# A change to a kernel

A Trainium2 kernel in Tile for eight cores. Each change is traced through the code before it is run; then its result is given, and at the end why.

## The inputs

From the reference program:

~~~python
kernel_name = 'mk_flamingo_gated_d1_seqx_r4_378b94'
~~~

The reference program's inputs, by name, type and shape, before any split over the cores:

~~~text
x: bfloat16 [16, 256, 256]
ctx_1024: bfloat16 [16, 256, 256]
g_xattn: bfloat16 [1]
g_ffn: bfloat16 [1]
L0_xattn_gamma_media: bfloat16 [256]
L0_xattn_beta_media: bfloat16 [256]
L0_xattn_gamma_lat: bfloat16 [256]
L0_xattn_beta_lat: bfloat16 [256]
L0_xattn_Wq: bfloat16 [256, 1024]
L0_xattn_bq: bfloat16 [1024]
L0_xattn_Wkv: bfloat16 [256, 2048]
L0_xattn_bkv: bfloat16 [2048]
L0_xattn_Wo: bfloat16 [1024, 256]
L0_xattn_bo: bfloat16 [256]
L0_ffn_Wg: bfloat16 [256, 8]
L0_ffn_bg: bfloat16 [8]
L0_ffn_W1: bfloat16 [8, 256, 1024]
L0_ffn_b1: bfloat16 [8, 1024]
L0_ffn_W2: bfloat16 [8, 1024, 256]
L0_ffn_b2: bfloat16 [8, 256]
~~~

## The kernel

This version passes the check below.

~~~python
import numpy as np
from concourse import bass, mybir
from concourse.libnrt import PhysicalAddress, get_dma_mask_from_physical, logical_to_physical_core_id
AF = mybir.ActivationFunctionType
OP = mybir.AluOpType
AX = mybir.AxisListType
BF = mybir.dt.bfloat16
F32 = mybir.dt.float32
F16 = mybir.dt.float16
I32 = mybir.dt.int32
EN = mybir.EngineType
EPS = 1e-5
RMAX = 1e18
H, DH, D, INNER, E, F = 8, 128, 256, 1024, 8, 1024
def input_shard_spec():
    s = (("core_a", "core_b", "hbm"), None, None)
    return {"x": s, "ctx_1024": s}
def kernel(tc, ins, outs):
    nc = tc.nc
    ins = {k: v[(slice(None),) * len(v.shape)] for k, v in ins.items()}
    out = outs[0][:, :, :]
    consts_np = np.concatenate([np.eye(128), np.triu(np.ones((128, 128)), 1),
                                np.tile(np.arange(8), (128, 1))], axis=1).astype(np.float32)
    consts_d = nc.inline_tensor(consts_np, name="consts_c")
    iota1_d = nc.inline_tensor(np.tile(np.arange(1, 513, dtype=np.float16), (128, 1)), name="iota1_c")
    with (
        tc.sbuf_pool(name="const", bufs=1) as cp,
        tc.sbuf_pool(name="work", bufs=2) as wp,
        tc.psum_pool(name="ps", bufs=3) as ps,
        tc.manual_schedule(),
    ):
        Kern(tc, nc, ins, out, cp, wp, ps, consts_d, iota1_d).run()
class Kern:
    def __init__(self, tc, nc, ins, out, cp, wp, ps, consts_d, iota1_d):
        self.tc, self.nc, self.ins, self.out = tc, nc, ins, out
        self.cp, self.wp, self.ps = cp, wp, ps
        self.consts_d, self.iota1_d = consts_d, iota1_d
        self.only = None
        self.side = []
    def big(self):
        return self.ps.tile([128, 2, 256], F32, name="st", tag="st")
    def od(self):
        return self.ps.tile([128, 512], F32, name="od", tag="od", bufs=2)
    def mm(self, shape, dt=F32):
        if self.only is not None:
            v = self.only[:, 0:int(np.prod(shape[1:]))]
            return v.rearrange("p (a c) -> p a c", a=shape[1]) if len(shape) == 3 else v
        return self.ps.tile(shape, dt, name="mm", tag="mm")
    def load(self):
        nc, cp, ins = self.nc, self.cp, self.ins
        sp, act, pool = nc.sync, nc.scalar, nc.gpsimd
        self.xt = [cp.tile([128, 2, D], BF, name=f"xt{b}") for b in range(2)]
        self.ct = [cp.tile([128, 2, D], BF, name=f"ct{b}") for b in range(2)]
        xv = ins["x"].rearrange("b (n p) d -> b p n d", p=128)
        cv = ins["ctx_1024"].rearrange("b (n p) d -> b p n d", p=128)
        sp.dma_start(out=self.xt[0][:], in_=xv[0])
        act.dma_start(out=self.ct[0][:], in_=cv[0])
        consts = cp.tile([128, 264], F32, name="consts")
        sp.dma_start(out=consts[:], in_=self.consts_d[:])
        self.ident, self.tri, self.iota8 = consts[:, 0:128], consts[:, 128:256], consts[:, 256:264]
        rowsA = cp.tile([128, 128], BF, name="rowsA")
        rowsB = cp.tile([128, 128], BF, name="rowsB")
        nc.vector.memset(rowsA[:], 0.0)
        pool.memset(rowsB[:], 0.0)
        self.R = {}
        r0 = 0
        for nm, n, eng in (("L0_xattn_gamma_media", 2, act), ("L0_xattn_beta_media", 2, pool), ("L0_xattn_gamma_lat", 2, act),
                           ("L0_xattn_beta_lat", 2, pool), ("L0_xattn_bq", 8, act)):
            eng.dma_start(out=rowsA[r0:r0 + n, :], in_=ins[nm].rearrange("(n p) -> n p", p=128))
            self.R[nm] = (0, r0)
            r0 += n
        r0 = 0
        for nm, n in (("L0_ffn_b1", 64), ("L0_ffn_b2", 16), ("L0_xattn_bkv", 16)):
            src = ins[nm]
            src = src.flatten() if len(src.shape) > 1 else src
            pool.dma_start(out=rowsB[r0:r0 + n, :], in_=src.rearrange("(n p) -> n p", p=128))
            self.R[nm] = (1, r0)
            r0 += n
        self.rows = (rowsA, rowsB)
        self.wkv = cp.tile([128, 2, 2 * INNER], BF, name="wkv")
        wkv = ins["L0_xattn_Wkv"].rearrange("(k p) n -> p k n", p=128)
        self.wq = cp.tile([128, 2, INNER], BF, name="wq")
        wq = ins["L0_xattn_Wq"].rearrange("(k p) n -> p k n", p=128)
        sp.dma_start(out=self.wkv[:, :, 0:INNER], in_=wkv[:, :, 0:INNER])
        act.dma_start(out=self.wq[:], in_=wq)
        sp.dma_start(out=self.wkv[:, :, INNER:2 * INNER], in_=wkv[:, :, INNER:2 * INNER])
        sp.dma_start(out=self.xt[1][:], in_=xv[1])
        sp.dma_start(out=self.ct[1][:], in_=cv[1])
        self.wo = cp.tile([128, 8, D], BF, name="wo")
        sp.dma_start(out=self.wo[:], in_=ins["L0_xattn_Wo"].rearrange("(k p) n -> p k n", p=128))
        ga = cp.tile([128, 2], BF, name="ga")
        for i, nm in enumerate(("g_xattn", "g_ffn")):
            sp.dma_start(out=ga[:, i:i + 1], in_=ins[nm].rearrange("(o n) -> o n", o=1).broadcast_to([128, 1]))
        self.bob = cp.tile([128, D], BF, name="bob")
        sp.dma_start(out=self.bob[:], in_=ins["L0_xattn_bo"].rearrange("(o n) -> o n", o=1).broadcast_to([128, D]))
        bg = cp.tile([128, E], BF, name="bg")
        sp.dma_start(out=bg[:], in_=ins["L0_ffn_bg"].rearrange("(o n) -> o n", o=1).broadcast_to([128, E]))
        wg = cp.tile([128, 2, E], BF, name="wg")
        sp.dma_start(out=wg[:], in_=ins["L0_ffn_Wg"].rearrange("(k p) n -> p k n", p=128))
        self.iota1 = cp.tile([128, 512], F16, name="iota1")
        sp.dma_start(out=self.iota1[:], in_=self.iota1_d[:])
        self.w1 = [cp.tile([128, 2, F], BF, name=f"w1_{e}") for e in range(E)]
        self.w2 = [cp.tile([128, 8, D], BF, name=f"w2_{e}") for e in range(E)]
        self.identb = cp.tile([128, 128], BF, name="identb")
        pool.tensor_copy(self.identb[:], self.ident)
        self.trib = cp.tile([128, 128], BF, name="trib")
        pool.tensor_copy(self.trib[:], self.tri)
        self.onesb = cp.tile([128, 128], BF, name="onesb")
        pool.memset(self.onesb[:], 1.0)
        self.wgf = cp.tile([128, 2, E], F32, name="wgf")
        pool.tensor_scalar(self.wgf[:], wg[:], 1.0 / (1.0 + 1e-6), None, OP.mult)
        self.wg = wg
        self.mx = [cp.tile([128, 2, 8], F32, name=f"mx{b}") for b in range(2)]
        self.OH = [cp.tile([128, 2, 2, E], F32, name=f"OH{b}") for b in range(2)]
        self.base = [cp.tile([128, E], F32, name=f"base{b}") for b in range(2)]
        self.bgf = cp.tile([128, E], F32, name="bgf")
        pool.tensor_scalar(self.bgf[:], bg[:], 1.0 / (1.0 + 1e-6), None, OP.mult)
        nc.scalar.preload_act_table_set("natural_log_exp_and_others")
        self.ga = ga
        self.tg = cp.tile([128, 2], F32, name="tg")
        self.cols = [cp.tile([128, 128], F32, name=f"cols{t}") for t in range(2)]
        self.kvT = cp.tile([128, 2, 1024], BF, name="kvT")
        self.vv = cp.tile([128, 8, INNER], BF, name="vv", tag="share")
        self.oT = cp.tile([128, H, 512], BF, name="oT")
        self.xr = cp.tile([128, 4, D], F32, name="xr")
        self.x2 = cp.tile([128, 4, D], F32, name="x2")
        self.yT = [cp.tile([128, 2, 768], BF, name=f"yT{b}") for b in range(2)]
        self.ye = [cp.tile([128, 2, 256], BF, name=f"ye{b}") for b in range(2)]
        self.xnb = [cp.tile([128, 2, D], BF, name=f"xnb{b}") for b in range(2)]
        self.pos1 = [cp.tile([128, 2, E], F32, name=f"pos1_{b}") for b in range(2)]
        self.ci = [cp.tile([128, 16], I32, name=f"ci{b}") for b in range(2)]
        self.bad = [cp.tile([128, 1], I32, name=f"bad{b}") for b in range(2)]
        self.rc = [cp.tile([128, 16], F32, name=f"rc{b}") for b in range(2)]
        self.pw = [[cp.tile([128, 2, 2], F32, name=f"{nm}{b}") for nm in ("w12", "s12")] for b in range(2)]
        self.passes = [(b, e) for b in range(2) for e in range(E)]
        self.regs, self.sr, self.P_, self.xs, self.hT = {}, {}, {}, {}, {}
        self.q, self.k, self.S_, self.PT_, self.O_, self.T_ = {}, {}, {}, {}, {}, {}
    def load_expert(self, i):
        e = i // 2
        w, src = (self.w2[e], "L0_ffn_W2") if i % 2 else (self.w1[e], "L0_ffn_W1")
        self.nc.sync.dma_start(out=w[:], in_=self.ins[src][e].rearrange("(k p) n -> p k n", p=128))
    def col(self, nm, i, n=1):
        t, r0 = self.R[nm]
        return self.cols[t][:, r0 + i:r0 + i + n]
    def front_rest(self):
        yield from self.ln_steps(1)
        yield from self.bo_fold()
        yield from self.center_gate()
    def gap(self, n):
        for _ in range(n):
            yield
    def spawn(self, g):
        if self.only is None:
            self.side.append(g)
        else:
            for _ in g:
                pass
    def tick(self, n=1):
        for _ in range(n):
            while self.side:
                g = self.side.pop(0)
                try:
                    next(g)
                    self.side.append(g)
                    break
                except StopIteration:
                    pass
    def drain(self):
        while self.side:
            self.tick()
    def make_cols(self, t):
        nc = self.nc
        pc = self.mm([128, 128], BF)
        nc.tensor.transpose(pc[:], self.rows[t][:], self.identb[:])
        nc.vector.tensor_copy(self.cols[t][:], pc[:])
    def make_tg(self):
        nc, tg = self.nc, self.tg
        nc.scalar.activation(tg[:], self.ga[:], AF.Exp, scale=2.0)
        nc.vector.tensor_scalar(tg[:], tg[:], 1.0, None, OP.add)
        nc.vector.reciprocal(tg[:], tg[:])
        nc.vector.tensor_scalar(tg[:], tg[:], -2.0, 1.0, OP.mult, OP.add)
    def bo_fold(self):
        nc = self.nc
        bvb = self.wp.tile([128, 8, 128], BF, name="bvb", tag="ys")
        nc.gpsimd.tensor_copy(bvb[:], self.col("L0_xattn_bkv", 8, 8)[:, :, None].broadcast_to([128, 8, 128]))
        yield
        p = self.mm([128, D])
        for h in range(H):
            nc.tensor.matmul(p[:], bvb[:, h, :], self.wo[:, h, :], start=h == 0, stop=h == 7)
        t = self.wp.tile([128, D], F32, name="tbo", tag="r", bufs=6)
        nc.vector.tensor_tensor(t[:], p[:], self.bob[:], OP.add)
        yield
        for n in range(4):
            nc.vector.scalar_tensor_tensor(self.xr[:, n, :], t[:], self.tg[:, 0:1], self.xt[n // 2][:, n % 2, :], OP.mult, OP.add)
            if n % 2:
                yield
    def center_gate(self):
        nc = self.nc
        p = self.mm([128, E])
        for k in range(2):
            nc.tensor.matmul(p[:], self.onesb[:], self.wg[:, k, :], start=k == 0, stop=k == 1)
        nc.vector.scalar_tensor_tensor(self.wgf[:], p[:, None, :].broadcast_to([128, 2, E]), -1.0 / D / (1.0 + 1e-6), self.wgf[:],
                                       OP.mult, OP.add)
        yield
    def ln_steps(self, b):
        nc, wp = self.nc, self.wp
        srcs = [(self.xt[b], 0), (self.xt[b], 1), (self.ct[b], 0), (self.ct[b], 1)]
        mv = wp.tile([128, 4, 2], F32, name="mv4")
        for i, (t, n) in enumerate(srcs):
            st = wp.tile([128, 6], F32, name="st6", bufs=4)
            nc.vector.bn_stats(st[:], t[:, n, :])
            yield
            nc.vector.bn_aggr(mv[:, i, :], st[:])
            yield
        rs = wp.tile([128, 4], F32, name="rs4")
        nc.vector.tensor_scalar(rs[:, 0:2], mv[:, 0:2, 1], 1.0 + EPS, EPS * EPS, OP.mult, OP.add)
        yield
        nc.vector.tensor_scalar(rs[:, 2:4], mv[:, 2:4, 1], EPS, None, OP.add)
        yield
        nc.scalar.activation(rs[:], rs[:], AF.Ln)
        nc.scalar.activation(rs[:], rs[:], AF.Exp, scale=-0.5)
        yield
        xh = wp.tile([128, 4, D], BF, name="xh", tag="xn", bufs=1)
        for i, (t, n) in enumerate(srcs):
            nc.vector.tensor_scalar(xh[:, i, :], t[:, n, :], mv[:, i, 0:1], rs[:, i:i + 1], OP.subtract, OP.mult)
            yield
        pt = self.mm([128, 2, 2, 256], BF)
        for w, nm in enumerate(("lat", "media")):
            for k in range(2):
                for i in range(2):
                    nc.tensor.transpose(pt[:, w, k, i * 128:(i + 1) * 128], xh[:, 2 * w + i, k * 128:(k + 1) * 128], self.identb[:])
        for w, nm in enumerate(("lat", "media")):
            for k in range(2):
                o = b * 512 + (256 if nm == "lat" else 0)
                nc.vector.tensor_scalar(self.kvT[:, k, o:o + 256], pt[:, w, k, :], self.col(f"L0_xattn_gamma_{nm}", k),
                                        self.col(f"L0_xattn_beta_{nm}", k), OP.mult, OP.add)
                yield
    def proj_v(self, b, jt, c):
        nc = self.nc
        p = self.mm([128, 512])
        o = b * 512 + jt * 128
        for k in range(2):
            nc.tensor.matmul(p[:], self.kvT[:, k, o:o + 128], self.wkv[:, k, INNER + c * 512:INNER + (c + 1) * 512],
                             start=k == 0, stop=k == 1)
        dst = self.vv[:, 4 * b + jt, c * 512:(c + 1) * 512]
        if jt % 2 == 0 or (b and c):
            nc.scalar.copy(dst, p[:])
        else:
            nc.vector.tensor_copy(dst, p[:])
        self.tick()
    def kproj(self, u):
        nc = self.nc
        b, h = divmod(u, 8)
        k_ = self.wp.tile([128, 512], BF, name="k", bufs=4)
        p = self.mm([128, 512])
        for k in range(2):
            nc.tensor.matmul(p[:], self.wkv[:, k, h * 128:(h + 1) * 128], self.kvT[:, k, b * 512:(b + 1) * 512],
                             start=k == 0, stop=k == 1)
        nc.vector.tensor_copy(k_[:], p[:])
        self.k[u] = k_
        self.tick(3)
    def qproj(self, u):
        nc = self.nc
        b, h = divmod(u, 8)
        q = self.wp.tile([128, 256], BF, name="q", bufs=4)
        p = self.mm([128, 512])
        for k in range(2):
            nc.tensor.matmul(p[:, 0:256], self.wq[:, k, h * 128:(h + 1) * 128], self.kvT[:, k, b * 512 + 256:(b + 1) * 512],
                             start=k == 0, stop=k == 1)
        nc.scalar.activation(q[:], p[:, 0:256], AF.Identity, bias=self.col("L0_xattn_bq", h))
        self.q[u] = q
    def score(self, u, hf):
        nc = self.nc
        q, k_ = self.q[u], self.k[u]
        if hf == 0:
            self.PT_[u] = self.wp.tile([128, 4, 256], BF, name="PT", bufs=4)
        PT = self.PT_[u]
        s = self.big()
        for j in range(2):
            jt = 2 * hf + j
            nc.tensor.matmul(s[:, j, :], k_[:, jt * 128:(jt + 1) * 128], q[:], start=True, stop=True)
        nc.scalar.activation(PT[:, 2 * hf:2 * hf + 2, :], s[:], AF.Exp, scale=DH ** -0.5)
    def add1(self, u):
        t1 = self.wp.tile([128, 2, 256], BF, name="t1", bufs=2)
        PT = self.PT_[u]
        (self.nc.gpsimd if u < 14 else self.nc.vector).tensor_tensor(t1[:], PT[:, 0:2, :], PT[:, 2:4, :], OP.add)
        self.T_[u] = t1
    def add2(self, u):
        t1 = self.T_.pop(u)
        t2 = self.wp.tile([128, 256], BF, name="t2", bufs=2)
        self.nc.vector.tensor_tensor(t2[:], t1[:, 0, :], t1[:, 1, :], OP.add)
        self.S_[u] = t2
        self.tick(2)
    def av(self, u):
        nc = self.nc
        b, h = divmod(u, 8)
        PT, t2 = self.PT_.pop(u), self.S_.pop(u)
        o = self.od()
        nc.tensor.matmul(o[:, 256:512], self.onesb[:], t2[:], start=True, stop=True)
        for j in range(4):
            nc.tensor.matmul(o[:, 0:256], self.vv[:, 4 * b + j, h * 128:(h + 1) * 128], PT[:, j, :], start=j == 0, stop=j == 3)
        r = self.wp.tile([128, 256], F32, name="r", tag="r", bufs=6)
        nc.scalar.activation(r[:], o[:, 256:512], AF.Ln)
        self.O_[u] = (o, r)
        self.tick(2)
    def rexp(self, u):
        b, h = divmod(u, 8)
        r = self.O_[u][1]
        self.nc.scalar.activation(r[:], r[:], AF.Exp, scale=-1.0)
        self.nc.sync.dma_start(out=self.rc[b][16 * h:16 * h + 16, :], in_=r[0:1, :])
    def norm(self, u):
        b, h = divmod(u, 8)
        o, r = self.O_.pop(u)
        self.nc.vector.tensor_tensor(self.oT[:, h, b * 256:(b + 1) * 256], o[:, 0:256], r[:], OP.mult)
        self.tick(2)
    def project_out(self, n):
        nc = self.nc
        p = self.mm([128, D])
        for h in range(H):
            nc.tensor.matmul(p[:], self.oT[:, h, n * 128:(n + 1) * 128], self.wo[:, h, :], start=h == 0, stop=h == 7)
        nc.vector.scalar_tensor_tensor(self.x2[:, n, :], p[:], self.tg[:, 0:1], self.xr[:, n, :], OP.mult, OP.add)
    def newton(self, rs, v):
        nc, wp = self.nc, self.wp
        nc.vector.tensor_scalar(rs[:].bitcast(I32), v[:].bitcast(I32), -0.5, 1597463007.0, OP.mult, OP.add)
        yield
        nt = wp.tile([128, 2], F32, name="nt2")
        for _ in range(3):
            nc.vector.scalar_tensor_tensor(nt[:], rs[:], -0.5, rs[:], OP.mult, OP.mult)
            yield
            nc.vector.tensor_tensor(nt[:], nt[:], v[:], OP.mult)
            yield
            nc.vector.scalar_tensor_tensor(rs[:], nt[:], 1.5, rs[:], OP.add, OP.mult)
            yield
    def route(self, b):
        nc, wp = self.nc, self.wp
        x2 = self.x2
        mv = wp.tile([128, 2, 2], F32, name="mv2")
        t = self.mm([128, 2, 256])
        for i in range(2):
            st = wp.tile([128, 6], F32, name="st6", bufs=4)
            nc.vector.bn_stats(st[:], x2[:, 2 * b + i, :])
            yield
            for k in range(2):
                nc.tensor.transpose(t[:, k, i * 128:(i + 1) * 128], x2[:, 2 * b + i, k * 128:(k + 1) * 128], self.ident)
            nc.vector.bn_aggr(mv[:, i, :], st[:])
            yield
        xT = wp.tile([128, 2, 256], F32, name="xT", bufs=1)
        nc.scalar.copy(xT[:], t[:])
        v = wp.tile([128, 2], F32, name="ve2")
        nc.vector.tensor_scalar(v[:], mv[:, :, 1], EPS, None, OP.add)
        yield
        rs = wp.tile([128, 2], F32, name="rs2")
        if b == 0:
            nc.scalar.activation(rs[:], v[:], AF.Ln)
            yield from self.gap(2)
            nc.scalar.activation(rs[:], rs[:], AF.Exp, scale=-0.5)
            yield from self.gap(2)
        else:
            yield from self.newton(rs, v)
        g = self.mm([128, 2, E])
        for i in range(2):
            for k in range(2):
                nc.tensor.matmul(g[:, i, :], xT[:, k, i * 128:(i + 1) * 128], self.wgf[:, k, :], start=k == 0, stop=k == 1)
        gs = wp.tile([128, 2, E], F32, name="gs")
        for i in range(2):
            nc.vector.scalar_tensor_tensor(gs[:, i, :], g[:, i, :], rs[:, i:i + 1], self.bgf[:], OP.mult, OP.add)
            yield
        mx, OH, base = self.mx[b], self.OH[b], self.base[b]
        ix = wp.tile([128, 2, 8], mybir.dt.uint32, name="ix")
        for i in range(2):
            nc.vector.max(mx[:, i, :], gs[:, i, :])
            yield
        for i in range(2):
            nc.vector.max_index(ix[:, i, :], mx[:, i, :], gs[:, i, :])
            yield
        ixf = wp.tile([128, 2, 2], F32, name="ixf")
        nc.vector.tensor_copy(ixf[:], ix[:, :, 0:2])
        yield
        nc.vector.tensor_tensor(OH[:], self.iota8[:, None, None, :].broadcast_to([128, 2, 2, E]),
                                ixf[:, :, :, None].broadcast_to([128, 2, 2, E]), OP.is_equal)
        yield
        M = wp.tile([128, 2, E], BF, name="M")
        nc.vector.tensor_tensor(M[:], OH[:, :, 0, :], OH[:, :, 1, :], OP.add)
        yield
        for i in range(2):
            nc.vector.tensor_scalar(self.xnb[b][:, i, :], x2[:, 2 * b + i, :], mv[:, i, 0:1], rs[:, i:i + 1], OP.subtract, OP.mult)
            yield
        C = self.mm([128, 3, E])
        for i in range(2):
            nc.tensor.matmul(C[:, 2, :], self.onesb[:], M[:, i, :], start=i == 0, stop=i == 1)
        nc.tensor.matmul(C[:, 0, :], self.trib[:], M[:, 0, :], start=True, stop=True)
        nc.tensor.matmul(C[:, 1, :], self.onesb[:], M[:, 0, :], start=True, stop=False)
        nc.tensor.matmul(C[:, 1, :], self.trib[:], M[:, 1, :], start=False, stop=True)
        ci = self.ci[b]
        N = wp.tile([128, E], F32, name="N")
        nc.vector.tensor_copy(N[:], C[:, 2, :])
        yield
        nc.vector.tensor_scalar(ci[:, 0:E], C[:, 2, :], 1.0, None, OP.max)
        yield
        inc = wp.tile([128, E], F32, name="inc")
        nc.vector.tensor_tensor_scan(inc[:], self.onesb[:, 0:E], N[:], 0.0, OP.mult, OP.add)
        yield
        nc.vector.scalar_tensor_tensor(self.pos1[b][:], C[:, 0:2, :], 1.0, M[:], OP.add, OP.mult)
        yield
        nc.vector.tensor_tensor(ci[:, 8:16], inc[:], N[:], OP.subtract)
        yield
        nc.vector.tensor_tensor(base[:], inc[:], N[:], OP.subtract)
        yield
    def pairs(self, b):
        nc, wp = self.nc, self.wp
        mx, OH, base = self.mx[b], self.OH[b], self.base[b]
        dw = wp.tile([128, 2], F32, name="dw")
        nc.vector.tensor_tensor(dw[:], mx[:, :, 0], mx[:, :, 1], OP.subtract)
        yield
        w12 = self.pw[b][0]
        nc.scalar.activation(dw[:], dw[:], AF.Tanh, scale=0.5)
        sl = wp.tile([128, 2, E], F32, name="sl")
        nc.vector.tensor_tensor(sl[:], self.pos1[b][:], base[:, None, :].broadcast_to([128, 2, E]), OP.add)
        yield
        nc.vector.tensor_scalar(w12[:, :, 0], dw[:], 0.5, 0.5, OP.mult, OP.add)
        yield
        so = wp.tile([128, 2, 2, E], F32, name="so")
        nc.vector.tensor_tensor(so[:], OH[:], sl[:, :, None, :].broadcast_to([128, 2, 2, E]), OP.mult)
        yield
        nc.vector.tensor_scalar(w12[:, :, 1], dw[:], -0.5, 0.5, OP.mult, OP.add)
        yield
        nc.vector.tensor_reduce(self.pw[b][1][:], so[:], AX.X, OP.add)
        yield
        nc.vector.tensor_scalar(w12[:], w12[:], self.tg[:, 1:2], None, OP.mult)
        yield
    def check_denominators(self, b):
        nc, wp = self.nc, self.wp
        good = wp.tile([128, 2, 16], F32, name="good")
        nc.vector.tensor_scalar(good[:, 0, :], self.rc[b][:], RMAX, None, OP.is_le)
        yield
        nc.vector.tensor_scalar(good[:, 1, :], self.rc[b][:], 1.0 / RMAX, None, OP.is_ge)
        yield
        nc.vector.tensor_tensor(good[:, 0, :], good[:, 0, :], good[:, 1, :], OP.mult)
        yield
        gsum = wp.tile([128, 1], F32, name="gsum")
        nc.vector.tensor_reduce(gsum[:], good[:, 0, :], AX.X, OP.add)
        yield
        gb = wp.tile([128, 1], BF, name="gb")
        nc.vector.tensor_copy(gb[:], gsum[:])
        yield
        p = self.mm([128, 1])
        nc.tensor.matmul(p[:], self.onesb[:], gb[:], start=True, stop=True)
        nc.vector.tensor_scalar(self.bad[b][:], p[:], 2047.5, None, OP.is_lt)
        yield
    def make_Pw(self, pw):
        nc, wp = self.nc, self.wp
        w12, s12 = pw
        Ps = wp.tile([128, 2, 512], BF, name="Ps")
        for i in range(2):
            Pw = wp.tile([128, 2, 512], BF, name="Pw", bufs=1)
            for c in range(2):
                nc.gpsimd.tensor_scalar(Pw[:, c, :], self.iota1[:], s12[:, i, c:c + 1], w12[:, i, c:c + 1], OP.is_equal, OP.mult)
            nc.gpsimd.tensor_tensor(Ps[:, i, :], Pw[:, 0, :], Pw[:, 1, :], OP.add)
        return Ps
    def load_regs(self, b):
        nc = self.nc
        _, vals = nc.values_load_multi_w_load_instructions(
            self.ci[b][0:1, 0:E], engines=[EN.PE, EN.Activation, EN.DVE], min_val=1, max_val=256,
            skip_runtime_bounds_check_because="counts over 256 tokens, clamped to at least 1")
        _, bases = nc.values_load_multi_w_load_instructions(
            self.ci[b][0:1, E:2 * E], engines=[EN.DVE], min_val=0, max_val=512,
            skip_runtime_bounds_check_because="exclusive sums of counts that add up to 512")
        return vals, bases
    def moves(self, j):
        nc = self.nc
        b, e = self.passes[j]
        n = self.regs[b][0][e]
        par = 2 * (j % 4)
        r = {}
        one, two, same = [(1, n)], [(1, n), (256, 2)], [(0, n)]
        for nm, eng, shapes in (("pe", nc.tensor, (one, same)), ("a", nc.scalar, (one, two)), ("v", nc.vector, (one, two))):
            r[nm], r[nm + "2"] = eng.shape_register(par), eng.shape_register(par + 1)
            eng.move_shape([r[nm], r[nm + "2"]], list(shapes))
        return r
    def safe_softmax(self, b):
        nc, wp = self.nc, self.wp
        scale = DH ** -0.5
        self.only = self.ps.tile([128, 512], F32, name="mm", tag="mm")
        pt = self.ps.tile([128, 4, 256], BF, name="st", tag="st")
        o = self.od()
        q = wp.tile([128, 256], BF, name="q", bufs=4)
        k_ = wp.tile([128, 512], BF, name="k", bufs=4)
        P = wp.tile([128, 2, 256], BF, name="Pf", tag="t1")
        PT = wp.tile([128, 4, 256], BF, name="PT", bufs=4)
        nm = wp.tile([128, 1], F32, name="nm", bufs=1)
        sm = wp.tile([128, 1], F32, name="sm", bufs=1)
        t, r0 = self.R["L0_xattn_bq"]
        with self.tc.For_i(0, H) as h:
            hs = bass.ds(h * 128, 128)
            s = self.mm([128, 512])
            for k in range(2):
                nc.tensor.matmul(s, self.wkv[:, k, hs], self.kvT[:, k, b * 512:(b + 1) * 512], start=k == 0, stop=k == 1)
            nc.vector.tensor_copy(k_[:], s)
            for k in range(2):
                nc.tensor.matmul(s[:, 0:256], self.wq[:, k, hs], self.kvT[:, k, b * 512 + 256:(b + 1) * 512], start=k == 0, stop=k == 1)
            nc.vector.tensor_scalar(q[:], s[:, 0:256], self.cols[t][:, bass.ds(h + r0, 1)], None, OP.add)
            for it in range(2):
                nc.tensor.matmul(s, q[:, it * 128:(it + 1) * 128], k_[:], start=True, stop=True)
                nc.vector.tensor_reduce(nm[:], s, AX.X, OP.max, negate=True)
                nc.vector.tensor_scalar(nm[:], nm[:], scale, None, OP.mult)
                nc.scalar.activation(P[:], s.rearrange("p (a c) -> p a c", a=2), AF.Exp, bias=nm[:], scale=scale, accum_out=sm[:])
                nc.vector.reciprocal(sm[:], sm[:])
                nc.vector.tensor_scalar(P[:], P[:], sm[:], None, OP.mult)
                for j in range(4):
                    nc.tensor.transpose(pt[:, j, it * 128:(it + 1) * 128], P[:, j // 2, (j % 2) * 128:(j % 2 + 1) * 128], self.identb[:])
            nc.vector.tensor_copy(PT[:], pt[:])
            for j in range(4):
                nc.tensor.matmul(o[:, 0:256], self.vv[:, 4 * b + j, hs], PT[:, j, :], start=j == 0, stop=j == 3)
            nc.vector.tensor_copy(self.oT[:, bass.ds(h, 1), b * 256:(b + 1) * 256].rearrange("p a c -> p (a c)"), o[:, 0:256])
        self.project_out(2 * b)
        self.project_out(2 * b + 1)
        for _ in self.route(b):
            pass
        if b:
            nc.scalar.preload_act_table_set("silu_and_others")
        self.only = None
    def guard(self, b):
        nc = self.nc
        _, (bad,) = nc.values_load_multi_w_load_instructions(
            self.bad[b][0:1, 0:1], min_val=0, max_val=1, skip_runtime_bounds_check_because="a comparison's result")
        with self.tc.If(bad != 0, preferred_fallthrough_block=True):
            self.safe_softmax(b)
    def onehot(self, j):
        nc, wp = self.nc, self.wp
        b, e = self.passes[j]
        r = self.sr[j] = self.moves(j)
        P = self.P_[j] = wp.tile([128, 2, 256], BF, name="Pm", bufs=3)
        for i in range(2):
            nc.vector.tensor_scalar(P[:, i, :].shape_from_register(r["v"]), self.iota1[:, 0:256].shape_from_register(r["v"]),
                                    self.pos1[b][:, i, e:e + 1], None, OP.is_equal)
            self.tick()
    def gather(self, j):
        nc, wp = self.nc, self.wp
        b, e = self.passes[j]
        r, P = self.sr[j], self.P_.pop(j)
        xg = self.mm([128, 2, 256])
        for k in range(2):
            for i in range(2):
                nc.tensor.matmul(xg[:, k, :].shape_from_register(r["pe"]), self.xnb[b][:, i, k * 128:(k + 1) * 128],
                                 P[:, i, :].shape_from_register(r["pe"]), start=i == 0, stop=i == 1)
        xs = self.xs[j] = wp.tile([128, 2, 256], BF, name="xs", bufs=2)
        nc.vector.tensor_copy(xs[:].shape_from_register(r["v2"]), xg[:].shape_from_register(r["v2"]))
        self.tick()
    def up(self, j):
        nc, wp = self.nc, self.wp
        b, e = self.passes[j]
        r, xs = self.sr[j], self.xs.pop(j)
        hT = self.hT[j] = wp.tile([128, 8, 256], BF, name="hT", bufs=2)
        t, r0 = self.R["L0_ffn_b1"]
        for g in range(4):
            p = self.big()
            fold = g % 2 == 1
            for q in range(2):
                m = 2 * g + q
                o = p[:, q, :]
                if fold:
                    row = r0 + e * 8 + m
                    nc.tensor.matmul(o.shape_from_register(r["pe"]), self.rows[t][:],
                                     self.identb[:, row:row + 1].broadcast_to([128, 256]).shape_from_register(r["pe2"]), start=True, stop=False)
                for k in range(2):
                    nc.tensor.matmul(o.shape_from_register(r["pe"]), self.w1[e][:, k, m * 128:(m + 1) * 128],
                                     xs[:, k, :].shape_from_register(r["pe"]), start=k == 0 and not fold, stop=k == 1)
            if fold:
                nc.scalar.activation(hT[:, 2 * g:2 * g + 2, :].shape_from_register(r["a2"]), p[:].shape_from_register(r["a2"]), AF.Silu)
            else:
                for q in range(2):
                    m = 2 * g + q
                    nc.scalar.activation(hT[:, m, :].shape_from_register(r["a"]), p[:, q, :].shape_from_register(r["a"]), AF.Silu,
                                         bias=self.col("L0_ffn_b1", e * 8 + m))
            yield
    def down(self, j):
        nc = self.nc
        b, e = self.passes[j]
        r, hT = self.sr[j], self.hT.pop(j)
        ye = self.ye[j % 2]
        o = self.od()
        for dm in range(2):
            y = o[:, dm * 256:(dm + 1) * 256]
            for m in range(8):
                nc.tensor.matmul(y.shape_from_register(r["pe"]), self.w2[e][:, m, dm * 128:(dm + 1) * 128],
                                 hT[:, m, :].shape_from_register(r["pe"]), start=m == 0, stop=m == 7)
                if m == 3 or (m == 7 and dm == 0):
                    yield
        for dm in range(2):
            y = o[:, dm * 256:(dm + 1) * 256]
            nc.vector.tensor_scalar(ye[:, dm, :].shape_from_register(r["v"]), y.shape_from_register(r["v"]),
                                    self.col("L0_ffn_b2", e * 2 + dm), None, OP.add)
            self.tick()
        nc.vector.tensor_copy(self.yT[b][:, :, bass.ds(self.regs[b][1][e], 256)], ye[:])
        self.tick()
        yield
    def ffn_pass(self, j, prev=True, ahead=True, hooks={}, late=False):
        up = self.up(j)
        dn = self.down(j - 1) if prev else iter(())
        for g in range(4):
            if late and g == 0:
                self.onehot(j + 1)
            next(up)
            next(dn, None)
            if g == (2 if late else 1) and ahead:
                self.gather(j + 1)
            if g == 2 and ahead and j + 2 < len(self.passes) and not (j + 2 == E):
                self.onehot(j + 2)
            self.tick(3)
            if g in hooks:
                hooks[g]()
        for _ in up:
            pass
        for _ in dn:
            pass
    def ptrans(self, Ps):
        nc, wp = self.nc, self.wp
        pt = self.mm([128, 4, 256], BF)
        for c in range(4):
            for i in range(2):
                nc.tensor.transpose(pt[:, c, i * 128:(i + 1) * 128], Ps[:, i, c * 128:(c + 1) * 128], self.identb[:])
        PsT = wp.tile([128, 4, 256], BF, name="PsT")
        nc.vector.tensor_copy(PsT[:], pt[:])
        return PsT
    def combine(self, b, PsT):
        nc, wp = self.nc, self.wp
        yT = self.yT[b]
        pt = self.mm([128, 4, 256], BF)
        for c in range(4):
            for k in range(2):
                nc.tensor.transpose(pt[:, c, k * 128:(k + 1) * 128], yT[:, k, c * 128:(c + 1) * 128], self.identb[:])
        ys = wp.tile([128, 4, 256], BF, name="ys", tag="ys")
        for c in range(2):
            (nc.scalar.copy if b and c == 0 else nc.vector.tensor_copy)(ys[:, 2 * c:2 * c + 2, :], pt[:, 2 * c:2 * c + 2, :])
        mine = self.cp.tile([128, 2, D], BF, name=f"mine{b}")
        yield
        for i in range(2):
            p = self.mm([128, 512])
            for c in range(4):
                nc.tensor.matmul(p[:, 0:D], PsT[:, c, i * 128:(i + 1) * 128], ys[:, c, :], start=c == 0, stop=c == 3)
            nc.vector.tensor_tensor(mine[:, i, :], p[:, 0:D], self.x2[:, 2 * b + i, :], OP.add)
        self.send(b, mine)
        yield
    def send(self, b, mine):
        tc, nc = self.tc, self.nc
        if b == 0:
            self.every = self.cp.tile([128, 2, 8, 2, D], BF, name="every", tag="share")
            nc.gpsimd.memset(self.every[:].rearrange("p b r n d -> p (b r n d)").bitcast(mybir.dt.uint32), 0)
        every = self.every[:, b]
        with tc.collective(replica_groups=[list(range(8))], shared_outs=[every], sems=1, alternate_barrier_sems=True) as cc:
            (recv,) = cc.sems
            for arm in tc.SwitchCoreId([EN.Pool], n=128):
                rank = arm.logical % 8
                first = arm.logical - rank
                root = PhysicalAddress.from_phys(logical_to_physical_core_id(first, 0))
                if rank:
                    mask = get_dma_mask_from_physical(arm.pa.phys, root.phys)
                    cc.remote_dma(every[:, rank], mine[:], remote_sem=recv, pid=root.pnc, routing_id=root.rid, dma_engine_mask=mask)
                else:
                    cc.wait_entry_barrier(synchronizes=[every])
                    total = sum(get_dma_mask_from_physical(logical_to_physical_core_id(first + r, 0), root.phys).bit_count() for r in range(1, 8))
                    cc.wait_inc(recv, total, acquire=[every])
        ov = self.out.rearrange("(r c) (n p) d -> c p r n d", c=2, p=128)
        nc.sync.dma_start(out=ov[b][:, 0], in_=mine[:])
        for n in range(2):
            nc.sync.dma_start(out=ov[b][:, 1:8, n, :], in_=every[:, 1:8, n, :])
    def run(self):
        nc = self.nc
        self.load()
        for b in range(2):
            nc.gpsimd.memset(self.yT[b][:].rearrange("p k n -> p (k n)").bitcast(mybir.dt.uint32), 0)
            nc.gpsimd.memset(self.ye[b][:].rearrange("p k n -> p (k n)").bitcast(mybir.dt.uint32), 0)
        def step(*gens):
            for g in gens:
                next(g, None)
        ln0 = self.ln_steps(0)
        for _ in range(14):
            step(ln0)
        self.make_cols(0)
        for _ in ln0:
            pass
        vq = [(0, jt, c) for c in range(2) for jt in range(4)] + [(1, jt, c) for c in range(2) for jt in range(4)]
        for u in range(-3, 16):
            if u + 3 < 16:
                self.load_expert(u + 3)
            if u >= 0:
                self.add2(u)
            if 0 <= u + 1 < 16:
                self.add1(u + 1)
            if 0 <= u + 2 < 16:
                self.score(u + 2, 0)
            if u >= 1:
                self.rexp(u - 1)
            if 0 <= u + 2 < 16:
                self.score(u + 2, 1)
            if u + 3 < 16:
                self.kproj(u + 3)
            if u >= 1:
                self.norm(u - 1)
            if u + 3 < 16:
                self.qproj(u + 3)
            for _ in range(0 if u == -3 else 2 if u < 0 else 1):
                if vq:
                    self.proj_v(*vq.pop(0))
            if u >= 0:
                self.av(u)
            if u == -2:
                self.make_tg()
                self.make_cols(1)
                self.side.append(self.front_rest())
            if u == 4:
                pass
            if u == 8:
                self.drain()
                self.project_out(0)
                self.project_out(1)
                self.side.append(self.route(0))
            if u == 10:
                self.side.append(self.check_denominators(0))
            if u == 13:
                self.drain()
                self.guard(0)
            if u == 14:
                self.regs[0] = self.load_regs(0)
                self.onehot(0)
        self.onehot(1)
        self.gather(0)
        self.rexp(15)
        nc.scalar.preload_act_table_set("silu_and_others")
        PsT, Ps, comb = {}, {}, []
        self.norm(15)
        self.side.append(self.pairs(0))
        def more():
            self.project_out(2)
            self.project_out(3)
            self.side.append(self.route(1))
        def tr(b):
            PsT[b] = self.ptrans(Ps[b])
        for j in range(2 * E):
            hooks = {}
            if j == 0:
                hooks[1] = more
            if j == 1:
                Ps[0] = self.make_Pw(self.pw[0])
            if j == 3:
                self.side.append(self.check_denominators(1))
            if j == E - 1:
                self.drain()
                self.guard(1)
                self.regs[1] = self.load_regs(1)
                self.side.append(self.pairs(1))
                hooks[0] = lambda: tr(0)
            if j == E:
                Ps[1] = self.make_Pw(self.pw[1])
            if j == E + 1:
                c0 = self.combine(0, PsT[0])
                hooks[2] = lambda: next(c0)
            if j == E + 2:
                hooks[2] = lambda: next(c0)
            if j == 2 * E - 1:
                hooks[1] = lambda: tr(1)
            self.ffn_pass(j, prev=j > 0, ahead=j + 1 < 2 * E, hooks=hooks, late=j == E - 1)
        for _ in self.down(2 * E - 1):
            pass
        for _ in self.combine(1, PsT[1]):
            pass
~~~

## The check

Each version is built for the chip and then run in the instruction-level simulator with its race detector on. The run must end, and the outputs must be finite and agree with the reference within bounds. A version can fail by a data race, a semaphore race, a deadlock, NaN or inf, wrong values, a read of memory that it has not written, or a refusal by the build. The simulator fills memory that was never written with NaN and refuses most reads of bytes that still belong to an earlier tile. Tile gives a tile its slot at its first write; tiles of one tag take their slots in the order in which the code first writes them, while other ready work may be reordered; a deadlock over slots is found when the kernel is built.

## Change 1, to the kernel above

~~~diff
--- before.py
+++ after.py
@@ -133,6 +133,7 @@
         self.rc = [cp.tile([128, 16], F32, name=f"rc{b}") for b in range(2)]
         self.pw = [[cp.tile([128, 2, 2], F32, name=f"{nm}{b}") for nm in ("w12", "s12")] for b in range(2)]
         self.passes = [(b, e) for b in range(2) for e in range(E)]
+        self.parts = {}
         self.regs, self.sr, self.P_, self.xs, self.hT = {}, {}, {}, {}, {}
         self.q, self.k, self.S_, self.PT_, self.O_, self.T_ = {}, {}, {}, {}, {}, {}
     def load_expert(self, i):
@@ -258,7 +259,7 @@
                              start=k == 0, stop=k == 1)
         nc.vector.tensor_copy(k_[:], p[:])
         self.k[u] = k_
-        self.tick(3)
+        self.tick(2)
     def qproj(self, u):
         nc = self.nc
         b, h = divmod(u, 8)
@@ -290,7 +291,7 @@
         t2 = self.wp.tile([128, 256], BF, name="t2", bufs=2)
         self.nc.vector.tensor_tensor(t2[:], t1[:, 0, :], t1[:, 1, :], OP.add)
         self.S_[u] = t2
-        self.tick(2)
+        self.tick()
     def av(self, u):
         nc = self.nc
         b, h = divmod(u, 8)
@@ -302,7 +303,7 @@
         r = self.wp.tile([128, 256], F32, name="r", tag="r", bufs=6)
         nc.scalar.activation(r[:], o[:, 256:512], AF.Ln)
         self.O_[u] = (o, r)
-        self.tick(2)
+        self.tick()
     def rexp(self, u):
         b, h = divmod(u, 8)
         r = self.O_[u][1]
@@ -319,6 +320,14 @@
         for h in range(H):
             nc.tensor.matmul(p[:], self.oT[:, h, n * 128:(n + 1) * 128], self.wo[:, h, :], start=h == 0, stop=h == 7)
         nc.vector.scalar_tensor_tensor(self.x2[:, n, :], p[:], self.tg[:, 0:1], self.xr[:, n, :], OP.mult, OP.add)
+    def project_part(self, n):
+        p = self.parts[n] = self.mm([128, 512])
+        for h in range(H - 1):
+            self.nc.tensor.matmul(p[:, 0:D], self.oT[:, h, n * 128:(n + 1) * 128], self.wo[:, h, :], start=h == 0, stop=False)
+    def project_rest(self, n):
+        nc, p, h = self.nc, self.parts.pop(n), H - 1
+        nc.tensor.matmul(p[:, 0:D], self.oT[:, h, n * 128:(n + 1) * 128], self.wo[:, h, :], start=False, stop=True)
+        nc.vector.scalar_tensor_tensor(self.x2[:, n, :], p[:, 0:D], self.tg[:, 0:1], self.xr[:, n, :], OP.mult, OP.add)
     def newton(self, rs, v):
         nc, wp = self.nc, self.wp
         nc.vector.tensor_scalar(rs[:].bitcast(I32), v[:].bitcast(I32), -0.5, 1597463007.0, OP.mult, OP.add)
@@ -385,6 +394,7 @@
         for i in range(2):
             nc.vector.tensor_scalar(self.xnb[b][:, i, :], x2[:, 2 * b + i, :], mv[:, i, 0:1], rs[:, i:i + 1], OP.subtract, OP.mult)
             yield
+        yield from self.gap(6 if b else 2)
         C = self.mm([128, 3, E])
         for i in range(2):
             nc.tensor.matmul(C[:, 2, :], self.onesb[:], M[:, i, :], start=i == 0, stop=i == 1)
@@ -516,8 +526,7 @@
         self.project_out(2 * b + 1)
         for _ in self.route(b):
             pass
-        if b:
-            nc.scalar.preload_act_table_set("silu_and_others")
+        nc.scalar.preload_act_table_set("silu_and_others")
         self.only = None
     def guard(self, b):
         nc = self.nc
@@ -606,7 +615,7 @@
                 self.gather(j + 1)
             if g == 2 and ahead and j + 2 < len(self.passes) and not (j + 2 == E):
                 self.onehot(j + 2)
-            self.tick(3)
+            self.tick(2)
             if g in hooks:
                 hooks[g]()
         for _ in up:
@@ -717,36 +726,34 @@
                 self.side.append(self.route(0))
             if u == 10:
                 self.side.append(self.check_denominators(0))
-            if u == 13:
-                self.drain()
-                self.guard(0)
-            if u == 14:
-                self.regs[0] = self.load_regs(0)
-                self.onehot(0)
-        self.onehot(1)
-        self.gather(0)
+        for n in (2, 3):
+            self.project_part(n)
+        self.drain()
         self.rexp(15)
         nc.scalar.preload_act_table_set("silu_and_others")
         PsT, Ps, comb = {}, {}, []
+        self.guard(0)
         self.norm(15)
+        for n in (2, 3):
+            self.project_rest(n)
+        self.regs[0] = self.load_regs(0)
+        self.onehot(0)
+        self.onehot(1)
+        self.gather(0)
+        self.side.append(self.route(1))
         self.side.append(self.pairs(0))
-        def more():
-            self.project_out(2)
-            self.project_out(3)
-            self.side.append(self.route(1))
         def tr(b):
             PsT[b] = self.ptrans(Ps[b])
         for j in range(2 * E):
             hooks = {}
-            if j == 0:
-                hooks[1] = more
             if j == 1:
                 Ps[0] = self.make_Pw(self.pw[0])
             if j == 3:
                 self.side.append(self.check_denominators(1))
-            if j == E - 1:
+            if j == E - 2:
                 self.drain()
                 self.guard(1)
+            if j == E - 1:
                 self.regs[1] = self.load_regs(1)
                 self.side.append(self.pairs(1))
                 hooks[0] = lambda: tr(0)
~~~

### Trace

1. The hunks, in the diff's order.
- `self.parts = {}`: a new dict, no memory.
- `kproj` tick 3 to 2, `add2` 2 to 1, `av` 2 to 1: fewer steps of the side generators.
- `project_part` and `project_rest`: a `[128, 512]` F32 tile of PSUM tag `mm` (bufs 3, one bank each) is held open between heads 0-6 and head 7.
- `route`: `gap(6 if b else 2)` before `C`.
- `safe_softmax`: the silu preload now runs for both values of `b`.
- `ffn_pass`: tick 3 to 2.
- `run`: `guard(0)`, `load_regs(0)` and `onehot(0)` move after the loop. Two parts are opened before the drain. `route(1)` is appended before `pairs(0)`, and the `more` hook is gone. `guard(1)` moves to j = 6.

2. Fewer ticks in the attention loop: is `kvT` for batch 1 written before it is read? `front_rest` joins `side` at the end of u = -2. `ln_steps(1)` has 8 + 2 + 1 + 4 + 4 = 19 yields, and the last `kvT` write is in step 19. The new ticks are: u = -1, kproj 2 and two `proj_v`, 4; u = 0, 1 + 2 + 1 + 1 = 5, so 9; u = 1, with norm's 2, 7, so 16; u = 2, 7, so 23. The first reader is `proj_v(1, 0, 0)` at u = 4, since `vq` gives up two items at each of u = -2 and -1 and one for each u from 0 to 3. `kproj(8)` comes at u = 5. Step 19 falls within u = 2, so this closes. `xr` and `wgf` are closed by `self.drain()` at u = 8.

3. `mm` slots while the parts are open: could the drain after `project_part` need a fourth slot? `route(0)` with its new gap has 28 yields: 4, 1, 4, 2, 2, 2, 1, 1, 1, 2, gap 2, 6. It starts after u = 8. u = 9 and u = 10 give 7 ticks each, so 14 steps. `check_denominators(0)` then joins. At u = 11 there are 7 ticks: route reaches 18, check 3. At u = 12 there are 6: check reaches 6, route 21. At u = 13 there are 4: check ends and route goes on in the same tick to 22, then 25. At u = 14, 26, 27, 28 and the end. Both are finished before the parts open, so the drain emits nothing and only two `mm` slots are held.

4. `guard(0)` with two parts open. `self.only` takes the third `mm` slot, and every `self.mm` call inside returns a view of it. `od` has two slots: `O_[15]` still holds one, because `norm(15)` comes later, and `O_[14]` was read by `norm(14)` at u = 15, which leaves one for `o`. The three `st` slots have been read by the Exp activations. This closes.

5. Do the open groups keep their sums? Each part has its own bank, and the Trainium skill's PSUM page says that a `first_mm` matmul clears bits in the whole bank of its output, and only in that bank. Matmuls of the guard in other banks leave the parts alone. Heads 0-6 of `oT[:, h, 256:512]` come from `norm(8)` to `norm(14)`, the last at u = 15. Head 7 comes from `norm(15)`, written before `project_rest`. The fallback writes columns 0:256 only. All operands are legal: bf16 from SBUF, with F32 out to PSUM. This closes.

6. Activation tables. `rexp(15)` precedes the silu preload. The fallback for b = 0 uses Exp and Ln, then reloads silu at its end, so the code after the `If` finds silu on either path. `route(1)` uses `newton`, with no Ln or Exp. This closes.

7. The new order in `side`: is `pairs(0)` still complete when `make_Pw(self.pw[0])` reads its results? The lines are:
`self.side.append(self.route(1))`
`self.side.append(self.pairs(0))`
and at j = 1 `Ps[0] = self.make_Pw(self.pw[0])`, called before `ffn_pass(1)` and with no drain in between. `tick` pops the first generator, advances it and appends it at the end, so two live generators alternate, beginning with route.

8. Ticks available in `ffn_pass(0, prev=False)`. g = 0: `tick(2)`, 2. g = 1: `gather(1)` 1, then 2, so 5. g = 2: `onehot(2)` ticks once per `i`, 2, then 2, so 9. g = 3: 2, so 11. `dn` is empty and `up` has no ticks. `onehot(0)`, `onehot(1)` and `gather(0)` ran before the appends, with `side` empty. The total is 11.

9. Of the 11 ticks, route takes the odd ones, 6, and pairs the even ones, 5. `route(1)` is far from its end after 6 steps, so it gives up no turns. The steps of `pairs(0)` are: 1 `dw`; 2 Tanh and `sl`; 3 `w12[:, :, 0]`; 4 `so`; 5 `w12[:, :, 1]`; 6 `tensor_reduce(self.pw[b][1][:], ...)`; 7 the multiplication by `tg`. After five steps, the reduction into `s12` has not been emitted, and neither has the `tg` scaling.

10. Does anything else write `s12` of batch 0? `self.pw` is made in `load` without a memset, and step 6 of `pairs` is the only writer. `safe_softmax` runs `route`, not `pairs`. `make_Pw` issues `nc.gpsimd.tensor_scalar(Pw[:, c, :], self.iota1[:], s12[:, i, c:c + 1], w12[:, i, c:c + 1], ...)`. In trace order this read of `s12` precedes its first write, so no dependency can tie it to that write, and the tile has no slot yet. The suspicion leads to a failure.

11. The count against the earlier version: `side` held `pairs(0)` alone, with 3 ticks at g = 0, 1 from `gather(1)` and 3 at g = 1, which makes 7 before the `more` hook added `route(1)`. All seven steps were emitted before j = 1. The new order and the smaller tick together remove this.

12. The remaining places. `guard(1)` at j = 6 follows a drain, after `check_denominators(1)` joined at j = 3; `vv` still owns the `share` slot, as `every` is written only in `send(0)` at j = 9. `load_regs(1)` at j = 7 precedes the late `onehot(8)`. `pairs(1)` is alone in `side` during pass 7, with 2 + 1 + 2 + 3 + 8 = 16 ticks for 7 steps, so `make_Pw(self.pw[1])` at j = 8 is safe. These close.

13. One fault was found, and it holds on every schedule because it lies in the emitted order: the GpSimd read of `s12` for batch 0 comes before any write of it. The unscaled `w12` would also give wrong gate weights, but it is a lesser result of the same shortfall. The forecast is a refusal or failure at a read of memory that was never written.

Verdict before the run: it reads memory that it has not written, or goes out of bounds (chance of passing: 3 in 100).

### Result

The version read memory that it had not written, or went out of bounds.

~~~text
concourse.bass_interp.WorkerFailure: Worker process crashed during simulation: 1 (exit code 1), 2 (exit code 1), 3 (exit code 1), 4 (exit code 1), 5 (exit code 1), 6 (exit code 1), 7 (exit code 1), 8 (exit code 1)
Worker 1 raised RuntimeError: Attempt to read data for sbuf tensor s120_201 (id: 71) accessed memory that's uninitialized
(The other workers' errors are in this exception's `raised`, and on stderr.)
~~~

## Trying a fix

Steps 9 and 10 found this: `s120_201` is batch 0's `s12`, read by `make_Pw` after five `pairs(0)` steps. A repair must supply two more steps; appending `pairs(0)` before `onehot(0)` uses five idle ticks and leaves `route(1)` where the change put it.

~~~diff
--- before.py
+++ after.py
@@ -738,9 +738,9 @@
             self.project_rest(n)
         self.regs[0] = self.load_regs(0)
+        self.side.append(self.pairs(0))
         self.onehot(0)
         self.onehot(1)
         self.gather(0)
         self.side.append(self.route(1))
-        self.side.append(self.pairs(0))
         def tr(b):
             PsT[b] = self.ptrans(Ps[b])
~~~

The two `onehot` calls and `gather(0)` give `pairs(0)` five ticks alone. In pass 0 it takes ticks 1 and 3, so the reduction and the `tg` scaling both precede `make_Pw`. `route(1)` then gets nine of the eleven ticks, and its one open `mm` tile beside a gather fits three slots. The moved guards and open PSUM groups remain the risk that the first fault may have hidden, but both traced clean. Chance of passing: 88 in 100.

The patched version passed the check.

The run confirms that `s12` is now written before `make_Pw`; the patched version was not run on a chip. The patch cures the fault with no wait written by hand: the write of `s12` is now traced before the read, so Tile orders the read after it. It gives up only the order of the two appends: `pairs(0)` is appended before `onehot(0)`. The order still rests on a tick count, so a drain before `make_Pw` would be firmer; `make_Pw(self.pw[1])` at j = 8 has the same shape. No run tested the moved guards alone.

## Why change 1 failed

The rule comes from the code's emission order and the message: a read traced before the only write of its tile gets no dependency on that write and finds memory that its tile has not written.

Before the change `pairs(0)` had `side` to itself for seven ticks, until `more` ran.

A chip would be harmed (not run): by the code, the one-hot compare would use leftover bytes as slot numbers, giving a wrong combine matrix.

The trace in hindsight. The forecast was right, and steps 9 and 10 decided it.

Step 12 is false where it says "`every` is written only in `send(0)` at j = 9". At j = 9 the hook's `next(c0)` stops at the yield after `mine` is made; `send(0)` runs at the second `next(c0)`, at j = E + 2 = 10. The closing on `share` still holds, since `guard(1)` is at j = 6.

Step 11 holds: order and tick act jointly, as `tick(3)` would give 15 ticks and `pairs(0)` all seven steps.

The unscaled `w12` of step 13 is absent from the patched version: the scaling is the seventh step of `pairs(0)`, emitted at tick 3 of pass 0, before `make_Pw`.

To carry over. When side generators are reordered or ticks are cut, recount the steps each generator gets before any consumer called at a fixed point without a drain. Emitting the consumer at the end of its producer generator removes that dependence.
